# A change to a kernel

A Trainium2 kernel in raw Bass. Each change is traced through the code before it is run; then its result is given, and at the end why.

## The inputs

From the reference program:

~~~python
kernel_name = 'mk_xattn_ffn_d2_seqx_r8_9ae9b9'
~~~

The reference program's inputs, by name, type and shape:

~~~text
x: float32 [8, 128, 128]
ctx_1024: float32 [8, 128, 128]
mask_1x1xSxS2_bk1: bool [1, 1, 128, 128]
L0_xattn_Wq: float32 [128, 128]
L0_xattn_bq: float32 [128]
L0_xattn_Wk: float32 [128, 128]
L0_xattn_bk: float32 [128]
L0_xattn_Wv: float32 [128, 128]
L0_xattn_bv: float32 [128]
L0_xattn_Wo: float32 [128, 128]
L0_xattn_bo: float32 [128]
L0_xattn_rpe_table: float32 [32, 16]
L0_ffn_U1: float32 [128, 32]
L0_ffn_V1: float32 [32, 512]
L0_ffn_b1: float32 [512]
L0_ffn_U2: float32 [512, 32]
L0_ffn_V2: float32 [32, 128]
L0_ffn_b2: float32 [128]
L1_xattn_Wq: float32 [16, 128, 8]
L1_xattn_bq: float32 [16, 8]
L1_xattn_Wk: float32 [16, 128, 8]
L1_xattn_bk: float32 [16, 8]
L1_xattn_Wv: float32 [16, 128, 8]
L1_xattn_bv: float32 [16, 8]
L1_xattn_Wo: float32 [128, 128]
L1_xattn_bo: float32 [128]
L1_ffn_gate_w: float32 [16, 128]
L1_ffn_w_gate: float32 [16, 128, 64]
L1_ffn_w_up: float32 [16, 128, 64]
L1_ffn_w_down: float32 [16, 64, 128]
L1_ffn_sw_gate: float32 [128, 64]
L1_ffn_sw_up: float32 [128, 64]
L1_ffn_sw_down: float32 [64, 128]
~~~

## The kernel

This version passes the check below. Parts that the changes do not touch are left out, as marked.

~~~python
from contextlib import ExitStack
import numpy as np
import concourse.bass as bass
from concourse import mybir
F32 = mybir.dt.float32
BF16 = mybir.dt.bfloat16
U8 = mybir.dt.uint8
ACT = mybir.ActivationFunctionType
ALU = mybir.AluOpType
AX = mybir.AxisListType
BATCH, SEQ, D = 8, 128, 128
HEADS, DK = 16, 8
HALF = HEADS // 2
PAIRS = BATCH // 2
TOK = 2 * SEQ
FF, RANK = 512, 32
FCH = FF // 128
EXPERTS, HID, TOPK = 16, 64, 8
# ... lines 19 to 25 stand in the diff
Q_PART = (0, 0, 0, 1, 1, 2)
K_PART = (0, 1, 2, 0, 1, 0)
PRODS = len(Q_PART)
HROWS = PRODS * DK
SROWS = 2 * HROWS
QROWS = SROWS + 3
VW = 32
def bass_xattn_ffn_moe(nc, x_d, ctx_d, mask_d, wqk_d, wv_d, wo_d, bqk_d, bv_d, rows_d, table_d, u1t_d, v1_d, b1_d,
                       u2t_d, v2_d, gate_d, wg_d, wu_d, wd_d, swd_d, ident_d, onehot_d, expsel_d, out_d):
    rel_d = nc.dram_tensor("rel_bias_scratch", (HEADS, REL + 1), F32, kind="Internal").ap()
    with ExitStack() as ctx:
        def sb(name, shape, dt=F32):
            return ctx.enter_context(nc.sbuf_tensor(name, shape, dt))
        sems = {}
        def sem(name):
            if name not in sems:
                sems[name] = ctx.enter_context(nc.semaphore(name))
            return sems[name]
        def after(eng, name, p, n=None, of=1):
            n = of if n is None else n
            v = p * of + n
            if not (isinstance(v, int) and v <= 0):
                eng.wait_ge(sem(name), v)
        def before(eng, name, p, of=1):
            if not (isinstance(p, int) and p == 0):
# ... lines 51 to 68 stand in the diff
            if isinstance(turn, str):
                return [u for u in BODY[ring] if u in LATE]
            skip = LATE if isinstance(turn, int) and turn == 0 else FRONT if isinstance(turn, int) and turn == PAIRS - 1 else []
            return [u for u in BODY[ring] if u not in skip]
        def number(ring, name, turn):
            k, body = len(BANKS[ring]), BODY[ring]
            assert len(body) % k == 0
            n = uses(ring, turn).index(name)
            if isinstance(turn, str) and turn == "setup":
                return n % k, n // k
            if isinstance(turn, int) and turn == 0:
                n += len(SETUP[ring])
                return n % k, n // k
            n += len(SETUP[ring]) + len(uses(ring, 0))
            if isinstance(turn, str):
                n += len(body) * (PAIRS - 2) + len(uses(ring, PAIRS - 1))
                return n % k, n // k
            return n % k, turn * (len(body) // k) + (n // k - len(body) // k)
        def fill(pe, ring, name, turn):
            k, n = number(ring, name, turn)
            if not (isinstance(n, int) and n == 0):
                pe.wait_ge(sem(f"{ring}_free{k}"), n)
            return BANKS[ring][k]
        def filled(ins, ring, name, turn):
            ins.then_inc(sem(f"{ring}_full{number(ring, name, turn)[0]}"), 1)
        def read(eng, ring, name, turn):
            k, n = number(ring, name, turn)
            eng.wait_ge(sem(f"{ring}_full{k}"), n + 1)
            return BANKS[ring][k]
        def free(ins, ring, name, turn):
            ins.then_inc(sem(f"{ring}_free{number(ring, name, turn)[0]}"), 1)
        def freed(eng, ring, name, turn):
            k, n = number(ring, name, turn)
            eng.wait_ge(sem(f"{ring}_free{k}"), n + 1)
        wqk = sb("wqk", [128, 2, 2, D])
        wv = sb("wv", [128, 2, D])
        wo = sb("wo", [128, 2, D])
        bqk = sb("bqk", [128, 4])
        bqs = sb("bqs", [128, 2])
        bvb = sb("bvb", [128, 2, 2 * D])
        rowb = sb("rowb", [128, 3, 2, D])
        table = sb("table", [BUCKETS, HEADS])
        onehot = sb("onehot", [BUCKETS, REL + 1])
        u1t = sb("u1t", [RANK, D])
        v1 = sb("v1", [RANK, FF])
# ... lines 114 to 116 left out
        w1 = sb("w1", [128, FF])
        w2 = sb("w2", [128, FCH, D])
# ... lines 119 to 121 left out
        gateT = sb("gateT", [128, EXPERTS])
# ... lines 123 to 126 left out
        ident = sb("ident", [128, 128])
        identb = sb("identb", [128, 128], BF16)
# ... lines 129 to 138 stand in the diff
        res = [sb(f"res{n}", [128, 2, D]) for n in range(4)]
        xs = [None] + [sb(f"x{n}", [128, 2, D]) for n in range(1, 4)]
# ... lines 141 to 143 left out
        xcT = sb("xcT_sb", [128, 2, TOK])
# ... lines 145 to 149 left out
        qf = sb("qf", [128, 2, TOK])
        qr = sb("qr", [128, 2, TOK])
        qsp = sb("qsp", [128, 3, 2, TOK], BF16)
        kf = sb("kf", [128, 2, TOK])
        kr = sb("kr", [128, 2, TOK])
        ksp = sb("ksp", [128, 3, 2, TOK], BF16)
        qz = [sb(f"qz{l}", [QROWS, HALF, 2, TOK], BF16) for l in range(2)]
# ... lines 157 to 170 stand in the diff
        ct3 = sb("ct3", [128, 2, 2, SEQ])
        fv = sb("fv", [128, FCH, TOK])
# ... lines 173 to 192 left out
        combT = sb("combT_sb", [3 * EXPERTS, TOK], BF16)
# ... lines 194 to 199 left out
        def _(sp):
            def load_pair(p):
                sp.dma_start(x0[:], x_d[bass.ds(2 * p, 2)].rearrange("b s d -> s b d")).then_inc(sem("x0_in"), 16)
                sp.dma_start(cx[:], ctx_d[bass.ds(2 * p, 2)].rearrange("b s d -> s b d")).then_inc(sem("cx_in"), 16)
            def stack_q(l, p):
                after(sp, f"q_split{l}", p)
                for n, part in enumerate(Q_PART):
                    for hh in range(2):
                        r = 2 * DK * n + DK * hh
                        sp.dma_start(qz[l][r:r + DK, :, hh, :],
                                     qsp[64 * hh:64 * hh + 64, part, l, :]).then_inc(sem(f"qz{l}_in"), 16)
            def stack_k(l, p):
# ... lines 212 to 221 stand in the diff
            sp.dma_start(wv[:], wv_d).then_inc(sem("proj_in"), 16)
            sp.dma_start(bqk[:], bqk_d).then_inc(sem("bqk_in"), 16)
            sp.dma_start(table[:], table_d).then_inc(sem("rel_in"), 16)
            sp.dma_start(onehot[:], onehot_d).then_inc(sem("rel_in"), 16)
            sp.dma_start(mask8[:], mask_d).then_inc(sem("mask_in"), 16)
            sp.dma_start(u1t[:], u1t_d).then_inc(sem("ffw_in"), 16)
            sp.dma_start(v1[:], v1_d).then_inc(sem("ffw_in"), 16)
# ... lines 229 to 231 left out
            sp.dma_start(bvb[:], bv_d.partition_broadcast(128)).then_inc(sem("bias_in"), 16)
            sp.dma_start(rowb[:], rows_d.partition_broadcast(128)).then_inc(sem("bias_in"), 16)
# ... lines 234 to 244 stand in the diff
            stack_k(0, 0)
            stack_q(0, 0)
# ... lines 247 to 254 left out
            def store(p, first):
                after(sp, "xout", p, of=2)
                sp.dma_start(out_d[bass.ds(first, 2)].rearrange("b s d -> s b d"), xout[:]).then_inc(sem("stored"), 16)
            def body(i):
                first = isinstance(i, int) and i == 0
                last = isinstance(i, int) and i == PAIRS - 1
# ... lines 261 to 276 stand in the diff
                if not first:
                    store(i - 1, out_row)
            after(sp, "res0", 0)
            body(0)
# ... lines 281 to 288 stand in the diff
        def _(pool):
            def power(n, p):
                after(pool, f"ve{n}", p)
                pool.tensor_tensor(rstd[:, n, :], ve[:, n, :], half[:, 0:2], ALU.pow).then_inc(sem(f"rstd{n}"), 1)
            def residual(n, src):
                pool.tensor_tensor(res[n][:], src[:], rowb[:, n], ALU.add).then_inc(sem(f"res{n}"), 1)
            def split_q(l, p, turn):
                freed(pool, "m", f"q{l}", turn)
                pool.tensor_tensor(qr[:, l], qf[:, l], qsp[:, 0, l], ALU.subtract).then_inc(sem(f"q_rest{l}"), 1)
                after(pool, f"q_mid{l}", p)
# ... lines 299 to 305 stand in the diff
                after(pool, f"k_mid{l}", p)
# ... lines 307 to 313 stand in the diff
                                   vf[:].rearrange("p (b l h d) -> p b l h d", b=2, l=2, d=DK)[:, :, l],
                                   bvb[:].rearrange("p b (l h d) -> p b l h d", l=2, d=DK)[:, :, l],
                                   ALU.add).then_inc(sem(f"va{l}"), 1)
# ... lines 317 to 324 left out
            split_k(0, 0, "setup")
            split_q(0, 0, "setup")
            split_k(1, 0, "setup")
            pool.wait_ge(sem("bias_in"), 32)
            after(pool, "x0_in", 0, of=16)
# ... lines 330 to 339 stand in the diff
                p = i - 1
                if not last:
# ... lines 342 to 350 left out
                if not last:
# ... lines 352 to 364 left out
        def _(act):
            def copy_turned(dst, name, turn):
                src = read(act, "m", name, turn)
                free(act.activation(dst, src[:, 0:TOK], ACT.Copy), "m", name, turn)
            def copy_front(turn):
                src = read(act, "m", "xcT", turn)
                free(act.activation(xcT[:], src[:], ACT.Copy), "m", "xcT", turn)
# ... lines 372 to 409 stand in the diff
                    f = 2 * n + k
                    ins = act.activation(fv[:, f], src[:, k * TOK:(k + 1) * TOK], ACT.Identity, bias=b1[:, f:f + 1])
                free(ins, "m", f"ff{n}", i)
                freed(act, "m", f"ff{n}", i)
                act.activation(fs[:, 2 * n:2 * n + 2], fv[:, 2 * n:2 * n + 2], ACT.Square, scale=GELU_A ** 0.5)\
                   .then_inc(sem("fsq"), 1)
            def gelu_tanh(n, i):
                after(act, "fw", i, n + 1, 2)
                act.activation(fs[:, 2 * n:2 * n + 2], fw[:, 2 * n:2 * n + 2], ACT.Tanh, scale=GELU_C)\
                   .then_inc(sem("ftanh"), 1)
            def router_squares(p):
                after(act, "xn3", p, of=2)
                for b in range(2):
                    act.activation(sq[:, b], xn[3][:, b], ACT.Square, accum_out=ss[:, b:b + 1]).then_inc(sem("ss"), 1)
            def router_tanh(p, turn):
                freed(act, "m", "logit", turn)
                act.activation(th[:], lg[:], ACT.Tanh, scale=0.5).then_inc(sem("th"), 1)
            def copy_comb(turn):
                src = read(act, "m", "combT", turn)
                v = src[:].bitcast(BF16)[0:3 * EXPERTS, 0:TOK]
                free(act.activation(combT[:], v, ACT.Copy), "m", "combT", turn)
            def gate_tanh(c, p, turn):
                if c >= 2:
                    after(act, "ga", p, c - 1, ECH + 1)
                if c < ECH:
                    src, rows = read(act, "s", f"gu{c}", turn), 128
                else:
# ... lines 437 to 444 stand in the diff
            copy_front("setup")
            project_k(0, "setup")
            project_q(0, 0, "setup")
            middle_k(0, 0)
            middle_q(0, 0)
            top_k1(0, "setup")
# ... lines 451 to 484 stand in the diff
                if not last:
                    copy_v(i + 1, i)
# ... lines 487 to 489 left out
                copy_turned(xnT[1][:], "xn1T", i)
                if not last:
# ... lines 492 to 497 left out
                if not last:
# ... lines 499 to 504 left out
                copy_turned(xnT[2][:], "xn2T", i)
# ... lines 506 to 513 left out
            with act.Fori(1, PAIRS - 1) as i:
                body(i)
# ... lines 516 to 523 stand in the diff
            gate_tanh(1, p, "tail")
            router_tanh(p, "tail")
            copy_comb("tail")
            for c in range(2, ECH + 1):
                gate_tanh(c, p, "tail")
        @block.vector
        def _(dve):
            def variance(n, src, p):
                for b in range(2):
                    dve.bn_stats(stats[:, n, b], src[:, b]).then_inc(sem(f"stats{n}"), 1)
                after(dve, f"stats{n}", p, of=2)
# ... lines 535 to 537 left out
                after(dve, f"mv{n}", p, of=2)
                dve.tensor_scalar(ve[:, n], mv[:, n, :, 1], LN_EPS, None, ALU.add).then_inc(sem(f"ve{n}"), 1)
            def normalize(n, src, p):
                after(dve, f"rstd{n}", p)
# ... lines 542 to 579 stand in the diff
                    free(dve.transpose(ct1[:, b], src[:]), "m", f"C{l}{b}", turn)
                for b in range(2):
                    freed(dve, "m", f"C{l}{b}", turn)
                    dve.reciprocal(crc[:, b], ct1[:, b, :, :, DK]).then_inc(sem(f"crc{l}"), 1)
                for b in range(2):
                    after(dve, f"crc{l}", p, b + 1, 2)
                    dve.tensor_tensor(ct2[:, b].rearrange("p q g d -> p g q d"), ct1[:, b, :, :, 0:DK],
                                      crc[:, b].unsqueeze(3).broadcast_to([128, 4, 4, DK]), ALU.mult)\
# ... lines 588 to 591 left out
            def add_residual(l, p, turn):
                n = 1 if l == 0 else 3
                src = read(dve, "m", f"o{l}", turn)
                after(dve, f"res{n - 1}", p)
                free(dve.tensor_tensor(xs[n][:], src[:, 0:TOK].rearrange("p (b d) -> p b d", b=2), res[n - 1][:],
                                       ALU.add), "m", f"o{l}", turn)
                freed(dve, "m", f"o{l}", turn)
            def gelu_argument(n, i):
                after(dve, "fsq", i, n + 1, 2)
                h = slice(2 * n, 2 * n + 2)
                dve.scalar_tensor_tensor(fw[:, h], fs[:, h], 1.0, fv[:, h], ALU.add, ALU.mult).then_inc(sem("fw"), 1)
            def gelu_output(n, i):
                after(dve, "ftanh", i, n + 1, 2)
                h = slice(2 * n, 2 * n + 2)
                dve.scalar_tensor_tensor(fh[:, h], fs[:, h], 1.0, fv[:, h], ALU.add, ALU.mult).then_inc(sem("fh"), 1)
# ... lines 607 to 632 left out
            def router_weights(p):
                after(dve, "sel", p)
                after(dve, "th", p)
                dve.scalar_tensor_tensor(sw[:], th[:], 1.0, sel[:], ALU.add, ALU.mult).then_inc(sem("sw"), 1)
                after(dve, "sw", p)
                dve.tensor_reduce(sws[:], sw[:], AX.X, ALU.add).then_inc(sem("sws"), 1)
# ... lines 639 to 647 left out
                dve.tensor_tensor(cr[:], comb[:], csp[:, :, 0], ALU.subtract).then_inc(sem("cr"), 1)
# ... lines 649 to 651 left out
                dve.tensor_tensor(csp[:, :, 2], cr[:], csp[:, :, 1], ALU.subtract).then_inc(sem("csp"), 1)
# ... lines 653 to 669 left out
            def output(p):
                dve.wait_ge(sem("stored"), 16 * (p + 1))
                after(dve, "down", p, of=ECH + 1)
                for b in range(2):
                    dve.tensor_tensor(xout[:, b], Y_BANK[:, b * D:(b + 1) * D], xs[3][:, b], ALU.add)\
                       .then_inc(sem("xout"), 1)
            dve.memset(nmw[:], 0.0).then_inc(sem("pads"), 1)
            dve.memset(cspw[:], 0.0).then_inc(sem("pads"), 1)
            dve.wait_ge(sem("half"), 1)
            after(dve, "x0_in", 0, of=16)
            variance(0, x0, 0)
            normalize(0, x0, 0)
            for l in range(2):
                dve.memset(qz[l][:], 0.0).then_inc(sem("stacks_cleared"), 1)
                dve.memset(kst[l][64:QROWS], 1.0).then_inc(sem("kst_ones"), 1)
# ... lines 685 to 688 left out
            dve.tensor_copy(identb[:], ident[:]).then_inc(sem("identb"), 1)
            dve.wait_ge(sem("gsq"), 1)
            dve.tensor_scalar(gss[:, 0:1], gss[:, 0:1], L2_EPS * L2_EPS, None, ALU.max).then_inc(sem("gss"), 1)
# ... lines 692 to 728 stand in the diff
                    variance(3, xs[3], p)
# ... lines 730 to 759 left out
            with dve.Fori(1, PAIRS - 1) as i:
# ... lines 761 to 768 stand in the diff
            normalize(3, xs[3], p)
            router_clamp(p)
            router_best(p, "tail")
            router_weights(p)
            for c in range(ECH + 1):
                hidden(c, p, "tail")
            output(p)
        @block.tensor
        def _(pe):
            def turn_tokens(n, name, i, turn):
                after(pe, f"xn{n}", i, of=2)
                dst = fill(pe, "m", name, turn)
                for b in range(2):
                    ins = pe.transpose(dst[:, b * SEQ:(b + 1) * SEQ], xn[n][:, b], ident[:])
                filled(ins, "m", name, turn)
            def turn_front(p, turn):
                after(pe, "xn0", p, of=2)
                after(pe, "cx_in", p, of=16)
                dst = fill(pe, "m", "xcT", turn)
                for k, src in enumerate((xn[0], cx)):
                    for b in range(2):
                        t = (2 * k + b) * SEQ
                        ins = pe.transpose(dst[:, t:t + SEQ], src[:, b], ident[:])
# ... lines 792 to 812 stand in the diff
                    after(pe, f"qz{l}_in", p, of=2 * PRODS * 16)
                for c in cs:
                    dst = fill(pe, "s", f"S{l}{b}{c}", turn)
                    for s in range(4):
                        hp, hh = (4 * c + s) // 2, (4 * c + s) % 2
                        tok = slice(b * SEQ, (b + 1) * SEQ)
# ... lines 819 to 850 stand in the diff
                dst = fill(pe, "m", f"C{l}{b}", turn)
                for c in range(4):
                    freed(pe, "t", f"T{l}{b}{c}", turn)
                    for s in range(4 * c, 4 * c + 4):
                        head = HALF * (s % 2) + s // 2
                        j, g = head // 4, head % 4
                        ins = pe.matmul(dst[32 * j:32 * j + VW, g * SEQ:(g + 1) * SEQ], va[:, l, b, head],
                                        pt[:, l, b, s], start=True, stop=True)
                filled(ins, "m", f"C{l}{b}", turn)
            def attention_out(l, p, turn):
                after(pe, f"ct3{l}", p, of=2)
                dst = fill(pe, "m", f"o{l}", turn)
                for b in range(2):
                    ins = pe.matmul(dst[:, b * D:(b + 1) * D], ct3[:, l, b], wo[:, l], start=True, stop=True)
                filled(ins, "m", f"o{l}", turn)
            def ffn_up(n, i):
                if n == 0:
                    freed(pe, "m", "xn1T", i)
                dst = fill(pe, "m", f"ff{n}", i)
# ... lines 870 to 908 left out
            def down(c, p, turn):
                rows = 128 if c < ECH else HID
                freed(pe, *(("t", f"cb{c}") if c < ECH else ("m", "shared")), turn)
                for b in range(2):
                    ins = pe.matmul(Y_BANK[:, b * D:(b + 1) * D], hT[0:rows, c % 2, b * SEQ:(b + 1) * SEQ],
                                    wd[:, c] if c < ECH else swd[:], start=(c == 0 and b == 0), stop=(c == ECH),
                                    skip_group_check=True)
# ... lines 916 to 923 left out
            dst = fill(pe, "m", "w1", "setup")
            filled(pe.matmul(dst[:], u1t[:], v1[:], start=True, stop=True), "m", "w1", "setup")
            dst = fill(pe, "m", "w2", "setup")
            for n in range(FCH):
                ins = pe.matmul(dst[:, n * D:(n + 1) * D], u2t[:, n * 128:(n + 1) * 128], v2[:], start=True, stop=True)
            filled(ins, "m", "w2", "setup")
            pe.wait_ge(sem("rel_in"), 32)
            dst = fill(pe, "m", "rel0", "setup")
# ... lines 932 to 940 stand in the diff
            turn_front(0, "setup")
# ... lines 942 to 948 stand in the diff
            def body(i):
                p = i - 1
# ... lines 951 to 995 stand in the diff
                    gate_up(1, i)
                turn_tokens(1, "xn1T", i, i)
# ... lines 998 to 1009 left out
                turn_tokens(2, "xn2T", i, i)
# ... lines 1011 to 1019 left out
            body(PAIRS - 1)
# ... lines 1021 to 1032 stand in the diff
            logits("tail")
            gate_up(0, "tail")
            gate_up(1, "tail")
            turn_weights(p, "tail")
            spread(0, "tail")
            spread(1, "tail")
            for c in range(ECH + 1):
                chunk(c, p, "tail")
def bucket_onehot():
    behind = np.maximum(np.arange(REL) - (SEQ - 1), 0)
# ... lines 1043 to 1047 left out
    out = np.zeros((BUCKETS, REL + 1), np.float32)
    out[bucket, np.arange(REL)] = 1.0
# ... lines 1050 to 1053 left out
        first = e * HID
# ... lines 1055 to 1099 left out
~~~

## The check

Each version is built for the chip and then run in the instruction-level simulator with its race detector on. The run must end, and the outputs must be finite and agree with the reference within bounds. A version can fail by a data race, a semaphore race, a deadlock, NaN or inf, wrong values, a read of memory that it has not written, or a refusal by the build. The simulator fills memory that was never written with NaN and refuses most reads of bytes that still belong to an earlier tile.

## Change 1, to the kernel above

~~~diff
--- before.py
+++ after.py
@@ -19,7 +19,7 @@
 ECH = EXPERTS * HID // 128
 BUCKETS, MAX_DISTANCE = 32, 512
 REL = 2 * SEQ - 1
-NEG = -float(2 ** 100)
+MASKED = float(2 ** 100)
 LN_EPS, L2_EPS = 1e-5, 1e-12
 GELU_C, GELU_A = 0.7978845608028654, 0.044715
 SCALE = float(DK) ** -0.5
@@ -51,18 +51,18 @@
                 eng.wait_ge(sem(name), p * of)
         bank = [ctx.enter_context(nc.psum_tensor(f"bank{i}", [128, 512], F32)) for i in range(8)]
         Y_BANK = bank[7]
-        FRONT = ["xcT", "k", "q0", "v"]
+        FRONT = ["xcT", "k0", "k1", "q0", "v0", "v1"]
         LATE = (["xn3T", "logit", "combT", "shared", "C10", "C11", "nmT10", "nmT11", "o1"]
                 + [f"{n}{c}" for n in ("gu", "cb") for c in range(ECH)]
                 + [f"{n}1{b}{c}" for n in "ST" for b in range(2) for c in range(4)])
         BODY = {
-            "m": ["nmT00", "xcT", "nmT10", "k", "q0", "nmT11", "C10", "nmT01", "C11", "C00", "o1", "C01",
-                  "xn3T", "logit", "v", "o0", "xn1T", "ff0", "ff1", "combT", "ffy", "xn2T", "q1", "shared"],
+            "m": ["xcT", "nmT10", "k0", "k1", "q0", "nmT11", "C10", "C11", "C00", "o1", "C01", "xn3T",
+                  "v0", "logit", "v1", "o0", "xn1T", "ff0", "ff1", "combT", "ffy", "xn2T", "q1", "shared"],
             "s": [f"S{lb}{c}" for lb in ("00", "10", "11", "01") for c in range(4)] + [f"gu{c}" for c in range(ECH)],
             "t": [f"T{lb}{c}" for lb in ("00", "10", "11", "01") for c in range(4)] + [f"cb{c}" for c in range(ECH)],
         }
         BANKS = {"m": bank[4:7], "s": bank[0:2], "t": bank[2:4]}
-        SETUP = {"m": ["w1", "w2", "rel0", "maskT", "gateT"] + FRONT, "s": [], "t": []}
+        SETUP = {"m": ["w1", "w2", "rel0", "gateT"] + FRONT, "s": [], "t": []}
         def uses(ring, turn):
             if isinstance(turn, str) and turn == "setup":
                 return SETUP[ring]
@@ -129,10 +129,8 @@
         expsel = sb("expsel", [3 * EXPERTS, ECH, 128], BF16)
         mask8 = sb("mask8", [SEQ, SEQ], U8)
         maskn = sb("maskn", [SEQ, SEQ])
-        masknT = sb("masknT", [SEQ, SEQ])
         relrow = sb("relrow", [HEADS, REL + 1])
         biasq = sb("biasq", [SEQ, HALF, 2, SEQ])
-        biaskp = sb("biaskp", [SEQ, 3, HALF, 2, SEQ], BF16)
         half = sb("half", [128, 4])
         x0 = sb("x0", [128, 2, D])
         cx = sb("cx", [128, 2, D])
@@ -157,14 +155,13 @@
         kst = [sb(f"kst{l}", [QROWS, HALF, TOK], BF16) for l in range(2)]
         vf = sb("vf", [128, 2 * TOK])
         va = sb("va", [128, 2, 2, HEADS, VW])
-        es = sb("es", [128, 2, 512])
+        es = sb("es", [128, 2, HEADS, SEQ])
         mx = sb("mx", [128, 2, 2, HEADS])
-        mr = sb("mr", [128, 2, 2, HEADS])
-        nmw = sb("nm", [128, 2, 2, 128], BF16)
-        nm = nmw[:, :, :, 0:3 * HEADS].rearrange("p l b (n h) -> p l b n h", n=3)
-        nmT = sb("nmT_sb", [3 * HEADS, 2, 2, SEQ], BF16)
+        mr = sb("mr", [128, 2, HEADS])
+        nmw = sb("nm", [128, 2, 128], BF16)
+        nm = nmw[:, :, 0:3 * HEADS].rearrange("p b (n h) -> p b n h", n=3)
+        nmT = sb("nmT_sb", [3 * HEADS, 2, SEQ], BF16)
         pt = sb("pt", [128, 2, 2, HEADS, SEQ])
-        biask = pt[:, 1, 0].rearrange("p (a b) q -> p a b q", b=2)
         ct1 = sb("ct1", [128, 2, 4, 4, 32])
         crc = sb("crc", [128, 2, 4, 4])
         ct2 = sb("ct2", [128, 2, 4, 4, DK])
@@ -212,10 +209,10 @@
                 for n, part in enumerate(K_PART):
                     r = 2 * DK * n
                     sp.dma_start(kst[l][r:r + 2 * DK, :, :], ksp[:, part, l, :]).then_inc(sem(f"kst{l}_in"), 16)
-            def max_rows(l, b, turn):
-                freed(sp, "m", f"nmT{l}{b}", turn)
-                sp.dma_start(qz[l][SROWS:QROWS, :, :, b * SEQ:(b + 1) * SEQ],
-                             nmT[:, l, b, :]).then_inc(sem(f"max{l}{b}_in"), 16)
+            def max_rows(b, turn):
+                freed(sp, "m", f"nmT1{b}", turn)
+                sp.dma_start(qz[1][SROWS:QROWS, :, :, b * SEQ:(b + 1) * SEQ],
+                             nmT[:, b, :]).then_inc(sem(f"max1{b}_in"), 16)
             sp.dma_start(ident[:], ident_d).then_inc(sem("ident_in"), 16)
             load_pair(0)
             sp.dma_start(wqk[:], wqk_d).then_inc(sem("proj_in"), 16)
@@ -234,11 +231,10 @@
             freed(sp, "m", "rel0", "setup")
             sp.dma_start(rel_d, relrow[:]).then_inc(sem("stored"), 16)
             sp.wait_ge(sem("stored"), 16)
-            for tile in (biasq, biask):
-                for hh in range(2):
-                    src = bass.AP(tensor=rel_d.tensor, offset=HALF * hh * (REL + 1),
-                                  ap=[[1, SEQ], [REL + 1, HALF], [1, SEQ]])
-                    sp.dma_start(tile[:, :, hh, :], src).then_inc(sem("biasqk_in"), 16)
+            for hh in range(2):
+                src = bass.AP(tensor=rel_d.tensor, offset=HALF * hh * (REL + 1),
+                              ap=[[1, SEQ], [REL + 1, HALF], [1, SEQ]])
+                sp.dma_start(biasq[:, :, hh, :], src).then_inc(sem("biasq_in"), 16)
             sp.wait_ge(sem("stacks_cleared"), 2)
             sp.wait_ge(sem("kst_ones"), 2)
             after(sp, "k_split0", 0)
@@ -261,16 +257,15 @@
                 out_row = 2 * (i - 1) if isinstance(i, int) else sp.snap(2 * i - 2)
                 if not last:
                     load_pair(i + 1)
-                max_rows(0, 0, i)
-                if not first:
-                    max_rows(1, 0, i)
-                    max_rows(1, 1, i)
-                max_rows(0, 1, i)
-                if not first:
+                if not first:
+                    max_rows(0, i)
+                    max_rows(1, i)
                     read(sp, "t", "T113", i)
+                else:
+                    read(sp, "s", "S013", i)
                 stack_k(1, i)
                 if not last:
-                    read(sp, "t", "T013", i)
+                    after(sp, "k_split0", i + 1)
                     stack_k(0, i + 1)
                     stack_q(0, i + 1)
                 stack_q(1, i)
@@ -281,8 +276,8 @@
             with sp.Fori(1, PAIRS - 1) as i:
                 body(i)
             body(PAIRS - 1)
-            max_rows(1, 0, "tail")
-            max_rows(1, 1, "tail")
+            max_rows(0, "tail")
+            max_rows(1, "tail")
             store(PAIRS - 1, 2 * (PAIRS - 1))
             sp.wait_ge(sem("stored"), 16 * (PAIRS + 1))
         @block.gpsimd
@@ -299,7 +294,7 @@
                 pool.tensor_tensor(qsp[:, 2, l], qr[:, l], qsp[:, 1, l], ALU.subtract).then_inc(sem(f"q_split{l}"), 1)
             def split_k(l, p, turn):
                 if l == 0:
-                    freed(pool, "m", "k", turn)
+                    freed(pool, "m", "k0", turn)
                 else:
                     after(pool, "k_top1", p)
                 pool.tensor_tensor(kr[:, l], kf[:, l], ksp[:, 0, l], ALU.subtract).then_inc(sem(f"k_rest{l}"), 1)
@@ -307,7 +302,7 @@
                 pool.tensor_tensor(ksp[:, 2, l], kr[:, l], ksp[:, 1, l], ALU.subtract).then_inc(sem(f"k_split{l}"), 1)
             def add_value_bias(l, p, turn):
                 if l == 0:
-                    freed(pool, "m", "v", turn)
+                    freed(pool, "m", "v1", turn)
                 elif not (isinstance(turn, int) and turn == 0):
                     read(pool, "m", "C11", turn)
                 pool.tensor_tensor(va[:, l, :, :, 0:DK],
@@ -330,10 +325,6 @@
             residual(0, x0)
             pool.wait_ge(sem("va_cleared"), 1)
             add_value_bias(0, 0, "setup")
-            for n in range(2):
-                pool.wait_ge(sem("bias_part"), n + 1)
-                dst = biask if n == 0 else biaskp[:, 2]
-                pool.tensor_tensor(dst[:], biask[:], biaskp[:, n], ALU.subtract).then_inc(sem("bias_rest"), 1)
             def body(i):
                 first = isinstance(i, int) and i == 0
                 last = isinstance(i, int) and i == PAIRS - 1
@@ -372,38 +363,56 @@
             def project_q(l, p, turn):
                 src = read(act, "m", f"q{l}", turn)[:, 0:TOK]
                 before(act, f"qz{l}_in", p, of=2 * PRODS * 16)
-                act.activation(qf[:, l], src, ACT.Identity, bias=bqs[:, l:l + 1], scale=SCALE)
-                free(act.activation(qsp[:, 0, l], src, ACT.Identity, bias=bqs[:, l:l + 1], scale=SCALE),
+                scale = SCALE if l else -SCALE
+                act.activation(qf[:, l], src, ACT.Identity, bias=bqs[:, l:l + 1], scale=scale)
+                free(act.activation(qsp[:, 0, l], src, ACT.Identity, bias=bqs[:, l:l + 1], scale=scale),
                      "m", f"q{l}", turn)
             def middle_q(l, p):
                 after(act, f"q_rest{l}", p)
                 act.activation(qsp[:, 1, l], qr[:, l], ACT.Copy).then_inc(sem(f"q_mid{l}"), 1)
             def project_k(p, turn):
-                src = read(act, "m", "k", turn)
+                bias = lambda l: bqk[:, 2 * l + 1:2 * l + 2]
+                src = read(act, "m", "k0", turn)
                 before(act, "kst0_in", p, of=PRODS * 16)
-                bias = lambda l: bqk[:, 2 * l + 1:2 * l + 2]
                 act.activation(kf[:, 0], src[:, 0:TOK], ACT.Identity, bias=bias(0))
-                act.activation(ksp[:, 0, 0], src[:, 0:TOK], ACT.Identity, bias=bias(0))
-                free(act.activation(kf[:, 1], src[:, TOK:2 * TOK], ACT.Identity, bias=bias(1)), "m", "k", turn)
+                free(act.activation(ksp[:, 0, 0], src[:, 0:TOK], ACT.Identity, bias=bias(0)), "m", "k0", turn)
+                src = read(act, "m", "k1", turn)
+                free(act.activation(kf[:, 1], src[:, 0:TOK], ACT.Identity, bias=bias(1)), "m", "k1", turn)
             def top_k1(p, turn):
                 before(act, "kst1_in", p, of=PRODS * 16)
-                freed(act, "m", "k", turn)
+                freed(act, "m", "k1", turn)
                 act.activation(ksp[:, 0, 1], kf[:, 1], ACT.Copy).then_inc(sem("k_top1"), 1)
             def middle_k(l, p):
                 after(act, f"k_rest{l}", p)
                 act.activation(ksp[:, 1, l], kr[:, l], ACT.Copy).then_inc(sem(f"k_mid{l}"), 1)
             def copy_v(p, turn):
-                src = read(act, "m", "v", turn)
-                before(act, "va1", p)
-                free(act.activation(vf[:], src[:], ACT.Copy), "m", "v", turn)
-            def max_turned(l, b, turn):
-                src = read(act, "m", f"nmT{l}{b}", turn)
+                for b in range(2):
+                    src = read(act, "m", f"v{b}", turn)
+                    if b == 0:
+                        before(act, "va1", p)
+                    free(act.activation(vf[:, b * TOK:(b + 1) * TOK], src[:, 0:TOK], ACT.Copy), "m", f"v{b}", turn)
+            def max_turned(b, turn):
+                src = read(act, "m", f"nmT1{b}", turn)
                 v = src[:].bitcast(BF16)[0:3 * HEADS, 0:SEQ]
-                free(act.activation(nmT[:, l, b], v, ACT.Copy), "m", f"nmT{l}{b}", turn)
-            def softmax(l, b, turn):
+                free(act.activation(nmT[:, b], v, ACT.Copy), "m", f"nmT1{b}", turn)
+            def weights(b, c, i):
+                after(act, f"mx0{b}", i, c + 1, 4)
+                for s in range(4 * c, 4 * c + 4):
+                    ins = act.activation(es[:, b, s], es[:, b, s], ACT.Exp, bias=mx[:, 0, b, s:s + 1], scale=-1.0)
+                ins.then_inc(sem(f"p0{b}"), 1)
+            def copy_weights(b, c, i):
+                src = read(act, "t", f"T0{b}{c}", i)
+                free(act.activation(pt[:, 0, b, 4 * c:4 * c + 4, :], src[:], ACT.Copy), "t", f"T0{b}{c}", i)
+            def softmax0(b, i):
+                weights(b, 0, i)
+                for c in range(1, 4):
+                    weights(b, c, i)
+                    copy_weights(b, c - 1, i)
+                copy_weights(b, 3, i)
+            def softmax1(b, turn):
                 for c in range(4):
-                    src = read(act, "t", f"T{l}{b}{c}", turn)
-                    free(act.activation(pt[:, l, b, 4 * c:4 * c + 4, :], src[:], ACT.Exp), "t", f"T{l}{b}{c}", turn)
+                    src = read(act, "t", f"T1{b}{c}", turn)
+                    free(act.activation(pt[:, 1, b, 4 * c:4 * c + 4, :], src[:], ACT.Exp), "t", f"T1{b}{c}", turn)
             def gelu_input(n, i):
                 src = read(act, "m", f"ff{n}", i)
                 for k in range(2):
@@ -437,8 +446,8 @@
                     src, rows = read(act, "m", "shared", turn), HID
                 act.activation(gth[0:rows, c % 2], src[0:rows, 0:TOK], ACT.Tanh, scale=0.5).then_inc(sem("gth"), 1)
             act.wait_ge(sem("bqk_in"), 16)
-            act.activation(bqs[:], bqk[:].rearrange("p (l n) -> p n l", n=2)[:, 0, :], ACT.Copy, scale=SCALE)\
-               .then_inc(sem("bqs"), 1)
+            act.activation(bqs[:, 0:1], bqk[:, 0:1], ACT.Copy, scale=-SCALE)
+            act.activation(bqs[:, 1:2], bqk[:, 2:3], ACT.Copy, scale=SCALE).then_inc(sem("bqs"), 1)
             act.wait_ge(sem("gate_in"), 16)
             act.activation(gsq[:], gate[:], ACT.Square, accum_out=gss[:, 0:1]).then_inc(sem("gsq"), 1)
             act.wait_ge(sem("bqs"), 1)
@@ -451,34 +460,28 @@
             middle_k(1, 0)
             copy_v(0, "setup")
             act.wait_ge(sem("b1_in"), 16)
-            act.wait_ge(sem("masked"), 2)
-            act.activation(biaskp[:, 0], biask[:], ACT.Copy).then_inc(sem("bias_part"), 1)
-            act.wait_ge(sem("bias_rest"), 1)
-            act.activation(biaskp[:, 1], biask[:], ACT.Copy).then_inc(sem("bias_part"), 1)
             def body(i):
                 p = i - 1
                 first = isinstance(i, int) and i == 0
                 last = isinstance(i, int) and i == PAIRS - 1
-                max_turned(0, 0, i)
-                softmax(0, 0, i)
+                softmax0(0, i)
                 if not last:
                     copy_front(i)
                 if not first:
-                    max_turned(1, 0, i)
+                    max_turned(0, i)
                 if not last:
                     project_k(i + 1, i)
                     project_q(0, i + 1, i)
                 if not first:
-                    max_turned(1, 1, i)
-                    softmax(1, 0, i)
+                    max_turned(1, i)
+                    softmax1(0, i)
                 if not last:
                     middle_k(0, i + 1)
                 if not first:
-                    softmax(1, 1, i)
+                    softmax1(1, i)
                 if not last:
                     middle_q(0, i + 1)
-                max_turned(0, 1, i)
-                softmax(0, 1, i)
+                softmax0(1, i)
                 if not first:
                     router_squares(p)
                     copy_turned(xnT[3][:], "xn3T", i)
@@ -516,8 +519,8 @@
             body(PAIRS - 1)
             p = PAIRS - 1
             for b in range(2):
-                max_turned(1, b, "tail")
-                softmax(1, b, "tail")
+                max_turned(b, "tail")
+                softmax1(b, "tail")
             router_squares(p)
             copy_turned(xnT[3][:], "xn3T", "tail")
             gate_tanh(0, p, "tail")
@@ -542,38 +545,34 @@
                 for b in range(2):
                     dve.tensor_scalar(xn[n][:, b], src[:, b], mv[:, n, b, 0:1], rstd[:, n, b:b + 1],
                                       ALU.subtract, ALU.mult).then_inc(sem(f"xn{n}"), 1)
-            def row_max(l, b, p, turn):
-                def reduce(c, src):
-                    return dve.tensor_reduce(mx[:, l, b, 4 * c:4 * c + 4], src.rearrange("p (h k) -> p h k", h=4),
-                                             AX.X, ALU.max)
+            def row_max0(b, i):
+                def least(c):
+                    freed(dve, "s", f"S0{b}{c}", i)
+                    dve.tensor_reduce(mx[:, 0, b, 4 * c:4 * c + 4], es[:, b, 4 * c:4 * c + 4], AX.X, ALU.min)\
+                       .then_inc(sem(f"mx0{b}"), 1)
                 for c in range(4):
-                    src = read(dve, "s", f"S{l}{b}{c}", turn)
-                    if l == 0:
-                        if c >= 2:
-                            after(dve, f"mx0{b}", p, c - 1, 4)
-                        free(dve.tensor_tensor(es[:, c % 2], src[:], biasq[:, 2 * c:2 * c + 2], ALU.add),
-                             "s", f"S{l}{b}{c}", turn)
-                        if c:
-                            freed(dve, "s", f"S{l}{b}{c - 1}", turn)
-                            reduce(c - 1, es[:, (c - 1) % 2]).then_inc(sem(f"mx0{b}"), 1)
-                    else:
-                        free(reduce(c, src[:]), "s", f"S{l}{b}{c}", turn)
-                if l == 0:
-                    freed(dve, "s", f"S{l}{b}3", turn)
-                    reduce(3, es[:, 1]).then_inc(sem(f"mx0{b}"), 1)
-                    after(dve, f"mx0{b}", p, of=4)
-                else:
-                    for c in (2, 3):
-                        freed(dve, "s", f"S{l}{b}{c}", turn)
-                to, src, rest = nm[:, l, b], mx[:, l, b], mr[:, l, b]
-                dve.tensor_scalar(to[:, 0], src, -1.0, None, ALU.mult).then_inc(sem(f"nm_a{l}"), 1)
-                after(dve, f"nm_a{l}", p, b + 1, 2)
-                dve.scalar_tensor_tensor(rest, src, -1.0, to[:, 0], ALU.mult, ALU.subtract)\
-                   .then_inc(sem(f"nm_b{l}"), 1)
-                after(dve, f"nm_b{l}", p, b + 1, 2)
-                dve.tensor_copy(to[:, 1], rest).then_inc(sem(f"nm_c{l}"), 1)
-                after(dve, f"nm_c{l}", p, b + 1, 2)
-                dve.tensor_tensor(to[:, 2], rest, to[:, 1], ALU.subtract).then_inc(sem(f"nm{l}{b}"), 1)
+                    src = read(dve, "s", f"S0{b}{c}", i)
+                    free(dve.tensor_tensor(es[:, b, 4 * c:4 * c + 4], src[:].rearrange("p (h k) -> p h k", h=4),
+                                           biasq[:, 2 * c:2 * c + 2].rearrange("p a b k -> p (a b) k"), ALU.add),
+                         "s", f"S0{b}{c}", i)
+                    if c:
+                        least(c - 1)
+                least(3)
+            def row_max1(b, p, turn):
+                for c in range(4):
+                    src = read(dve, "s", f"S1{b}{c}", turn)
+                    free(dve.tensor_reduce(mx[:, 1, b, 4 * c:4 * c + 4], src[:].rearrange("p (h k) -> p h k", h=4),
+                                           AX.X, ALU.max), "s", f"S1{b}{c}", turn)
+                for c in (2, 3):
+                    freed(dve, "s", f"S1{b}{c}", turn)
+                to, src, rest = nm[:, b], mx[:, 1, b], mr[:, b]
+                dve.tensor_scalar(to[:, 0], src, -1.0, None, ALU.mult).then_inc(sem("nm_a"), 1)
+                after(dve, "nm_a", p, b + 1, 2)
+                dve.scalar_tensor_tensor(rest, src, -1.0, to[:, 0], ALU.mult, ALU.subtract).then_inc(sem("nm_b"), 1)
+                after(dve, "nm_b", p, b + 1, 2)
+                dve.tensor_copy(to[:, 1], rest).then_inc(sem("nm_c"), 1)
+                after(dve, "nm_c", p, b + 1, 2)
+                dve.tensor_tensor(to[:, 2], rest, to[:, 1], ALU.subtract).then_inc(sem(f"nm1{b}"), 1)
             def context(l, p, turn):
                 for b in range(2):
                     src = read(dve, "m", f"C{l}{b}", turn)
@@ -692,37 +691,34 @@
             dve.wait_ge(sem("gate_norm"), 1)
             dve.tensor_scalar(gsq[:], gate[:], gss[:, 1:2], None, ALU.mult).then_inc(sem("gate_normed"), 1)
             dve.wait_ge(sem("mask_in"), 16)
-            dve.tensor_scalar(maskn[:], mask8[:], NEG, None, ALU.mult).then_inc(sem("maskn"), 1)
+            dve.tensor_scalar(maskn[:], mask8[:], MASKED, None, ALU.mult).then_inc(sem("maskn"), 1)
             free(dve.tensor_copy(w1[:], read(dve, "m", "w1", "setup")[:]), "m", "w1", "setup")
             free(dve.tensor_scalar(w2[:], read(dve, "m", "w2", "setup")[:].rearrange("p (n d) -> p n d", n=FCH),
                                    0.5, None, ALU.mult), "m", "w2", "setup")
             src = read(dve, "m", "rel0", "setup")
-            free(dve.tensor_copy(relrow[:], src[0:HEADS, 0:REL + 1]), "m", "rel0", "setup")
-            free(dve.tensor_copy(masknT[:], read(dve, "m", "maskT", "setup")[:, 0:SEQ]), "m", "maskT", "setup")
+            free(dve.tensor_scalar(relrow[:], src[0:HEADS, 0:REL + 1], -1.0, None, ALU.mult), "m", "rel0", "setup")
             free(dve.tensor_copy(gateT[:], read(dve, "m", "gateT", "setup")[:, 0:EXPERTS]), "m", "gateT", "setup")
             dve.wait_ge(sem("expsel_in"), 16)
             dve.tensor_copy(expsel[:], expself[:]).then_inc(sem("expsel"), 1)
-            dve.wait_ge(sem("biasqk_in"), 64)
-            freed(dve, "m", "maskT", "setup")
-            for tile, m in ((biasq, maskn), (biask, masknT)):
-                v = tile[:].rearrange("p a b k -> p (a b) k")
-                dve.tensor_tensor(v, v, m[:].unsqueeze(1).broadcast_to([SEQ, HEADS, SEQ]), ALU.add)\
-                   .then_inc(sem("masked"), 1)
-            dve.wait_ge(sem("masked"), 2)
+            dve.wait_ge(sem("biasq_in"), 32)
+            v = biasq[:].rearrange("p a b k -> p (a b) k")
+            dve.tensor_tensor(v, v, maskn[:].unsqueeze(1).broadcast_to([SEQ, HEADS, SEQ]), ALU.add)\
+               .then_inc(sem("masked"), 1)
+            dve.wait_ge(sem("masked"), 1)
             dve.wait_ge(sem("pads"), 2)
             def body(i):
                 p = i - 1
                 first = isinstance(i, int) and i == 0
                 last = isinstance(i, int) and i == PAIRS - 1
-                row_max(0, 0, i, i)
+                row_max0(0, i)
                 if not last:
                     after(dve, "x0_in", i + 1, of=16)
                     variance(0, x0, i + 1)
                     normalize(0, x0, i + 1)
                 if not first:
-                    row_max(1, 0, p, i)
-                    row_max(1, 1, p, i)
-                row_max(0, 1, i, i)
+                    row_max1(0, p, i)
+                    row_max1(1, p, i)
+                row_max0(1, i)
                 if not first:
                     context(1, p, i)
                     add_residual(1, p, i)
@@ -761,8 +757,8 @@
                 body(i)
             body(PAIRS - 1)
             p = PAIRS - 1
-            row_max(1, 0, p, "tail")
-            row_max(1, 1, p, "tail")
+            row_max1(0, p, "tail")
+            row_max1(1, p, "tail")
             context(1, p, "tail")
             add_residual(1, p, "tail")
             variance(3, xs[3], p)
@@ -792,21 +788,19 @@
                 filled(ins, "m", "xcT", turn)
             def keys(turn):
                 freed(pe, "m", "xcT", turn)
-                dst = fill(pe, "m", "k", turn)
                 for l in range(2):
-                    ins = pe.matmul(dst[:, l * TOK:(l + 1) * TOK], wqk[:, l, 1], xcT[:, 1], start=True, stop=True)
-                filled(ins, "m", "k", turn)
+                    dst = fill(pe, "m", f"k{l}", turn)
+                    filled(pe.matmul(dst[:, 0:TOK], wqk[:, l, 1], xcT[:, 1], start=True, stop=True),
+                           "m", f"k{l}", turn)
             def queries(l, turn):
                 freed(pe, "m", "xn2T" if l else "xcT", turn)
                 dst = fill(pe, "m", f"q{l}", turn)
                 ins = pe.matmul(dst[:, 0:TOK], wqk[:, l, 0], xnT[2][:] if l else xcT[:, 0], start=True, stop=True)
                 filled(ins, "m", f"q{l}", turn)
-            def value_rows(turn):
-                dst = fill(pe, "m", "v", turn)
-                for b in range(2):
-                    ins = pe.matmul(dst[:, b * TOK:(b + 1) * TOK], xcT[:, 1, b * SEQ:(b + 1) * SEQ], wv[:],
-                                    start=True, stop=True)
-                filled(ins, "m", "v", turn)
+            def value_rows(b, turn):
+                dst = fill(pe, "m", f"v{b}", turn)
+                filled(pe.matmul(dst[:, 0:TOK], xcT[:, 1, b * SEQ:(b + 1) * SEQ], wv[:], start=True, stop=True),
+                       "m", f"v{b}", turn)
             def scores(l, b, cs, p, turn):
                 if b == 0 and 0 in cs:
                     after(pe, f"kst{l}_in", p, of=PRODS * 16)
@@ -819,32 +813,28 @@
                         ins = pe.matmul(dst[:, s * SEQ:(s + 1) * SEQ], qz[l][0:SROWS, hp, hh, tok],
                                         kst[l][0:SROWS, hp, tok], start=True, stop=True)
                     filled(ins, "s", f"S{l}{b}{c}", turn)
-            def turn_max(l, b, p, turn):
-                after(pe, f"nm{l}{b}", p)
-                dst = fill(pe, "m", f"nmT{l}{b}", turn)
-                ins = pe.transpose(dst[:].bitcast(BF16)[:, 0:SEQ], nmw[:, l, b], identb[:])
-                filled(ins, "m", f"nmT{l}{b}", turn)
-            def add_biases(b, c, turn):
-                dst = fill(pe, "t", f"T0{b}{c}", turn)
-                for n in range(3):
-                    pe.matmul(dst[:], identb[:], biaskp[:, n, 2 * c:2 * c + 2], start=(n == 0), stop=False,
-                              skip_group_check=True)
-            def scores_turned(l, b, p, turn):
+            def turn_max(b, p, turn):
+                after(pe, f"nm1{b}", p)
+                dst = fill(pe, "m", f"nmT1{b}", turn)
+                ins = pe.transpose(dst[:].bitcast(BF16)[:, 0:SEQ], nmw[:, b], identb[:])
+                filled(ins, "m", f"nmT1{b}", turn)
+            def turn_weights0(b, cs, i):
+                for c in cs:
+                    after(pe, f"p0{b}", i, c + 1, 4)
+                    dst = fill(pe, "t", f"T0{b}{c}", i)
+                    for s in range(4):
+                        ins = pe.transpose(dst[:, s * SEQ:(s + 1) * SEQ], es[:, b, 4 * c + s], ident[:])
+                    filled(ins, "t", f"T0{b}{c}", i)
+            def scores1_turned(b, p, turn):
+                after(pe, f"max1{b}_in", p, of=16)
                 for c in range(4):
-                    if l == 1:
-                        fill(pe, "t", f"T{l}{b}{c}", turn)
-                    elif c >= 2:
-                        add_biases(b, c, turn)
-                    dst = BANKS["t"][number("t", f"T{l}{b}{c}", turn)[0]]
+                    dst = fill(pe, "t", f"T1{b}{c}", turn)
                     tok = slice(b * SEQ, (b + 1) * SEQ)
-                    if c == 0:
-                        after(pe, f"max{l}{b}_in", p, of=16)
                     for s in range(2):
                         hp = 2 * c + s
                         ins = pe.matmul(dst[:, 2 * s * SEQ:(2 * s + 2) * SEQ].rearrange("p (h q) -> p h q", h=2),
-                                        kst[l][:, hp, tok], qz[l][:, hp, :, tok], start=(l == 1), stop=True,
-                                        skip_group_check=(l == 0))
-                    filled(ins, "t", f"T{l}{b}{c}", turn)
+                                        kst[1][:, hp, tok], qz[1][:, hp, :, tok], start=True, stop=True)
+                    filled(ins, "t", f"T1{b}{c}", turn)
             def values(l, b, p, turn):
                 if b == 0:
                     after(pe, f"va{l}", p)
@@ -932,9 +922,6 @@
             ins = pe.matmul(dst[0:HEADS, 0:REL + 1], table[:], onehot[:], start=True, stop=True)
             filled(ins, "m", "rel0", "setup")
             pe.wait_ge(sem("ident_in"), 16)
-            pe.wait_ge(sem("maskn"), 1)
-            dst = fill(pe, "m", "maskT", "setup")
-            filled(pe.transpose(dst[:, 0:SEQ], maskn[:], ident[:]), "m", "maskT", "setup")
             pe.wait_ge(sem("gate_normed"), 1)
             dst = fill(pe, "m", "gateT", "setup")
             filled(pe.transpose(dst[:, 0:EXPERTS], gsq[:], ident[0:EXPERTS, 0:EXPERTS]), "m", "gateT", "setup")
@@ -942,7 +929,8 @@
             pe.wait_ge(sem("proj_in"), 32)
             keys("setup")
             queries(0, "setup")
-            value_rows("setup")
+            value_rows(0, "setup")
+            value_rows(1, "setup")
             pe.wait_ge(sem("identb"), 1)
             pe.wait_ge(sem("wo_in"), 16)
             pe.wait_ge(sem("kst_ones"), 2)
@@ -951,45 +939,43 @@
                 first = isinstance(i, int) and i == 0
                 last = isinstance(i, int) and i == PAIRS - 1
                 scores(0, 0, range(4), i, i)
-                if first:
-                    pe.wait_ge(sem("bias_rest"), 2)
-                add_biases(0, 0, i)
-                add_biases(0, 1, i)
-                turn_max(0, 0, i, i)
-                scores_turned(0, 0, i, i)
+                turn_weights0(0, (0, 1), i)
+                if not first:
+                    scores(1, 0, (0, 1), p, i)
+                turn_weights0(0, (2, 3), i)
+                if not first:
+                    scores(1, 0, (2, 3), p, i)
                 if not last:
                     turn_front(i + 1, i)
                 if not first:
-                    scores(1, 0, range(4), p, i)
                     scores(1, 1, (0, 1), p, i)
-                    turn_max(1, 0, p, i)
+                    turn_max(0, p, i)
                     scores(1, 1, (2, 3), p, i)
                 if not last:
                     keys(i)
                     queries(0, i)
                 scores(0, 1, (0, 1), i, i)
                 if not first:
-                    turn_max(1, 1, p, i)
-                    scores_turned(1, 0, p, i)
+                    turn_max(1, p, i)
+                    scores1_turned(0, p, i)
                 scores(0, 1, (2, 3), i, i)
                 if not first:
-                    scores_turned(1, 1, p, i)
+                    scores1_turned(1, p, i)
                     values(1, 0, p, i)
-                turn_max(0, 1, i, i)
-                add_biases(1, 0, i)
-                add_biases(1, 1, i)
-                if not first:
                     values(1, 1, p, i)
-                scores_turned(0, 1, i, i)
+                turn_weights0(1, range(4), i)
                 values(0, 0, i, i)
                 if not first:
                     attention_out(1, p, i)
                 values(0, 1, i, i)
                 if not first:
                     turn_tokens(3, "xn3T", p, i)
+                if not last:
+                    value_rows(0, i)
+                if not first:
                     logits(i)
                 if not last:
-                    value_rows(i)
+                    value_rows(1, i)
                 attention_out(0, i, i)
                 if not first:
                     gate_up(0, i)
@@ -1021,12 +1007,12 @@
             p = PAIRS - 1
             scores(1, 0, range(4), p, "tail")
             scores(1, 1, (0, 1), p, "tail")
-            turn_max(1, 0, p, "tail")
+            turn_max(0, p, "tail")
             scores(1, 1, (2, 3), p, "tail")
-            scores_turned(1, 0, p, "tail")
-            turn_max(1, 1, p, "tail")
+            scores1_turned(0, p, "tail")
+            turn_max(1, p, "tail")
             values(1, 0, p, "tail")
-            scores_turned(1, 1, p, "tail")
+            scores1_turned(1, p, "tail")
             values(1, 1, p, "tail")
             attention_out(1, p, "tail")
             turn_tokens(3, "xn3T", p, "tail")
~~~

### Trace

1. Hunks in order.
 - `NEG` becomes `MASKED` (+2^100).
 - Ring m: `k` and `v` are split into `k0,k1` and `v0,v1`; `nmT00,nmT01,maskT` go; v0/logit/v1 are reordered.
 - Buffers: `masknT`, `biaskp`, `biask` removed; `es` becomes [128,2,16,128]; `nm`, `mr`, `nmT` lose the l axis.
 - SP: `max_rows` for l=1 only; bias DMAs halved to `biasq_in`; T013 wait replaced by `k_split0`; `S013` read in turn 0.
 - Pool: waits on k0 and v1; bias splitting removed.
 - ACT: q0 scale negated, `weights`/`copy_weights` added, `bqs` in two writes.
 - DVE: `row_max0` with min, `row_max1`; relrow negated; mask waits removed.
 - PE: `turn_weights0` transposes `es`; bias matmuls and maskT removed.

2. Arithmetic for l=0. q0 and its bias carry -SCALE (`bqk[:,0:1]`; column 2 still feeds l=1), so S0 = -score. relrow is times -1 and masked places get +2^100, hence es = -(score+bias). `ALU.min` gives mx = -max. `Exp(scale=-1.0, bias=mx)` is exp(score - max); masked entries give 0. The values agree. Transposing es[q,k] gives [k,q], and slot 4c+s is the slot order of `scores` (hp=(4c+s)//2), as the old turned scores had.

3. Ring m counts. The body has 12+12=24 names, divisible by 3. Setup is 4+6=10; turn 0 uses 24-9=15, total 25; turns 1 and 2 add 48; turn 3 adds 18; the tail starts at 91. PE order in a middle turn is xcT, nmT10, k0, k1, q0, nmT11, C10, C11, C00, o1, C01, xn3T, v0, logit, v1, o0, xn1T: the list order. Setup (w1,w2,rel0,gateT,xcT,k0,k1,q0,v0,v1) and tail (nmT10,nmT11,C10,C11) match too. In s, S10 is cut 2+2 but stays in order; T00,T10,T11,T01 holds in t.

4. Can a fill wait on a later free? k1 takes xcT's bank, freed by `copy_front`. q0 takes nmT10's, freed by `max_turned(0)`, ahead of project_k on ACT. nmT11 takes k0's, C10 takes k1's, C11 takes q0's, C00 takes nmT11's: all freed earlier by ACT. o1 and C01 take C10's and C11's, freed in DVE `context(1)`. xn3T takes C00's at distance 3, as before. logit now takes C01's, where it had o1's. Could DVE need logit before freeing C01? `context` transposes b=0 then b=1 before other work, and xn3T already needs C00 freed, so C01's free follows at once. v0 takes o1's (add_residual), v1 takes xn3T's, copied by ACT just before copy_v. o0 takes v0's; copy_v waits only on va1, which needs C11, already filled. No cycle among the printed lines.

5. Turn 0 of ring m: xcT is use 10, bank 1, after q0 (7); k0 11 after v0; k1 12 after v1; q0 13 after xcT; C00 14 after k0; v1 17 after C00; o0 18 after C01. All are freed in time.

6. Softmax loop. `p0{b}` rises 4 per turn; PE waits 4i+c+1. ACT runs weights 0, weights 1, copy 0, weights 2, copy 1; PE needs p=1 for T0 and the free of T0 for T2. This progresses. DVE: `least(c)` waits for the S free of its own add, so the es read is ordered; `mx0{b}` rises 4 per turn. The next turn's DVE write to es needs a new S bank full, which PE issues after the old transposes; MATMULs complete in program order. PE had waited p0, so ACT's mx reads are also over.

7. Removed waits around maskn. DVE writes `maskn` and increments `maskn`, which no printed line now waits for; the masked add reads it on the same engine. A DVE pipeline flush does not protect such a read, as the Trainium skill on VectorE warns. Is there a semaphore path? The relrow op comes later on DVE, whose queue is strict FIFO; its completion frees rel0, SP waits `freed(sp,"m","rel0")`, stores, loads biasq, and DVE waits `biasq_in` 32. That path carries maskn's completion.

8. Who orders `stack_k(1,i)` after k_split1? `stack_k` holds no wait. Formerly in turn 0 PE waited `bias_rest` 2, issued by Pool after `split_k(1,0)`; that wait is gone. The new `read(sp,"s","S013",i)`: PE issues S013 after turn_front(1), which needs xn0 of pair 1, which needs rstd0=2. That second increment must be a Pool `power` in the body, since ve0 reaches it only there, hence after setup's split_k(1,0). Each Q7 is FIFO and completion needs all eight, so k_split1 is done. In later turns T113 comes after the turn_front too. In the last turn turn_front is absent, and the order rests on the earlier `stack_q(1,2)` wait and Pool lines left out; the diff does not alter that path.

9. Overwriting kst0/qz0 for i+1. The last readers of turn i are now S012/S013. Turn 0 waits S013; other turns wait T113, which PE issues after `scores(0,1,(2,3))`. The source is guarded by `after(sp,"k_split0", i+1)` and by q_split0 in stack_q. Can SP's wait hang? k_split0 needs ACT middle_k, after softmax1(0), which needs max10_in, issued earlier on SP. Closed. cx reload also follows, since turn_front precedes T113 or S013.

10. k and v halves. Pool's split_k(0) waits k0, freed by the second read after kf0 and ksp0. top_k1 waits k1. vf is complete at v1's free; overwriting va0 is safe because v1 is filled after `values(0,1)`. For va1, `C11` is filled after C10, so its wait covers both.

11. bqs: the first write has no increment, the second has; ACT is FIFO, so `bqs`>=1 covers both.

12. l=1 max path: nm_a/b/c rise two per turn, matching `b+1, 2`. nm[:,b] is [128,3,16], nmT 48x128 fills three rows of 16x128. freed on c=2,3 covers both s banks before mx is read.

13. Legality and space. The add has one PSUM and one SBUF input with equal [128,4,128] shapes; fp32 es, ident and PSUM output agree. es grows 12288 bytes; biaskp alone returns 12288. Unwritten memory: es is written before every Exp; pt[:,0] by copies before values; qz0's top rows are not read.

14. Weighing: no fault appears. The riskiest new access is SP's kst1 stacking in turn 0, closed by `read(sp, "s", "S013", i)` through xn0 and rstd0; next is maskn, closed by `biasq_in`. Some Pool and DVE body lines are unseen. The forecast is that the version will pass.

Verdict before the run: it passes the check (chance of passing: 88 in 100).

### Result

The version passed the check.

## Why change 1 passed

A near version failed with a data race:

~~~text
RaceCondition: Single-core race (core 0)
WRITE(kst0) without proper synchronization with prior op READ(kst0) which is PE instruction #57, but this WRITE is only synchronized with PE instructions through #55. The current op is SDMA packets on HWDGE queue of SP (qSPDynamicHW) engines 0,1,2,3,4,5,6,7,8,9,10,11,12,13,14,15 (#52 on engine 0).
Prior Instruction I-2036 :  PE Matmult out=[dt.float32@bank0_set+128:[[512, 128], [1, 128]]] in=[dt.bfloat16@kst0_set+128:[[2048, 96], [1, 128]], dt.bfloat16@qz0_set+384:[[4096, 96], [1, 128]]] start_tensor_calc=True stop_tensor_calc=True tile_size=(128, 128) tile_position=(0, 0) 
[cut]
~~~

From that version to this one (the hunks that bear on the fault; 4 others are left out):

~~~diff
--- before.py
+++ after.py
@@ -262,4 +262,6 @@
                     max_rows(1, i)
                     read(sp, "t", "T113", i)
+                else:
+                    read(sp, "s", "S013", i)
                 stack_k(1, i)
                 if not last:
~~~

The weak place is SP restacking `kst[0]` for the next pair. Before change 1, `read(sp, "t", "T013", i)` covered every turn, since the turned scores read `kst0`. Now T0 banks hold transposes of `es`, so the last readers of `kst[0]` and `qz[0]` are the matmuls of `scores(0, 1, (2, 3), i, i)`.

`after(sp, "k_split0", i + 1)` guards only the source. It follows from `keys(i)`, which PE issues before `scores(0, 1, (0, 1), i, i)`. In turns with `not first`, T113 comes after those scores. Turn 0 has no T113, so `read(sp, "s", "S013", i)` supplies the order; PE's matmuls complete in program order, by the Trainium skill's TensorE page.

The near version lacks that `else`. Its message names a WRITE of `kst0` from SP's queue against PE #57, synchronized only through #55. The operands at `kst0_set+128` and `qz0_set+384`, writing bank0 at +128, are pair slot 0, half 1, sequence 1: the second matmul of S010. #55 is likely the q0 matmul, which ACT reads before `middle_k(0, i + 1)`. The deciding rule is in the code and message: a restack needs a wait that covers the last reader.

On a chip. No chip run of this version is shown, and a pass in the simulator leaves that open.

The trace in hindsight. The forecast was right. Step 9 decided it: it named S012/S013 as last readers and gave S013 for turn 0 and T113 for the other turns. Step 14 ranked the `kst1` stacking first, while the near run shows the same wait also carries `kst0`, as step 9 had it. The ring counts 24, 10, 15, 25 and 91 and the 12288 bytes recount correctly. Step 8 rested partly on left-out Pool lines for the last turn, and step 4 on printed lines only; the pass settles in the simulator the doubts about hangs and about `k_split1`.

To carry over. When a change moves the last read of a restacked buffer to another instruction, check in every turn, the first above all, that the overwriting DMA has a wait that covers that new last read, such as one on its own increment or on that of a later matmul on PE; a wait on the new data's source need not cover it.
